# A change to a kernel

A Trainium2 kernel in raw Bass. Each change is traced through the code before it is run; then its result is given, and at the end why.

## The inputs

From the reference program:

~~~python
kernel_name = 'mk_recurrent_d2_jaxref_r4_d43df7'
~~~

The reference program's inputs, by name, type and shape:

~~~text
L0_attn_x: float32 [4, 2048, 256]
L0_attn_Wk: float32 [256, 256]
L0_attn_Wv: float32 [256, 256]
L0_attn_Wr: float32 [256, 256]
L0_attn_Wo: float32 [256, 256]
L0_attn_time_decay: float32 [256]
L0_attn_time_first: float32 [256]
L0_attn_mix_k: float32 [1, 1, 256]
L0_attn_mix_v: float32 [1, 1, 256]
L0_attn_mix_r: float32 [1, 1, 256]
L0_ffn_W1: float32 [256, 1024]
L0_ffn_b1: float32 [1024]
L0_ffn_W2: float32 [1024, 256]
L0_ffn_b2: float32 [256]
L1_attn_W_DQ: float32 [256, 64]
L1_attn_W_UQ: float32 [64, 256]
L1_attn_W_QR: float32 [64, 128]
L1_attn_W_DKV: float32 [256, 64]
L1_attn_W_UK: float32 [64, 256]
L1_attn_W_UV: float32 [64, 256]
L1_attn_W_KR: float32 [256, 8]
L1_attn_W_O: float32 [256, 256]
L1_ffn_W_r: float32 [256, 256]
L1_ffn_W_k: float32 [256, 256]
L1_ffn_W_v: float32 [256, 256]
L1_ffn_mu_r: float32 [256]
L1_ffn_mu_k: float32 [256]
~~~

## The kernel

This version passes the check below. Parts that the changes do not touch are left out, as marked.

~~~python
from contextlib import ExitStack
import numpy as np
import concourse.bass as bass
import concourse.mybir as mybir
F32 = mybir.dt.float32
F16 = mybir.dt.float16
I32 = mybir.dt.int32
ALU = mybir.AluOpType
ACT = mybir.ActivationFunctionType
P = 128
BATCH, SEQ, DIM = 4, 2048, 256
TOKENS = BATCH * SEQ
KT = DIM // P
CH = 512
NCH = TOKENS // CH
CPB = SEQ // CH
TPC = CH // P
INTER = 1024
MT = INTER // P
# ... lines 20 to 37 left out
def layer0(nc, a, x1_d, ident, rows_out, early):
    with ExitStack() as ctx:
        def sb(name, shape, dt=F32):
            return ctx.enter_context(nc.sbuf_tensor(name, shape, dt))
        def sem(name):
            return ctx.enter_context(nc.semaphore(name))
# ... lines 44 to 56 left out
        first = sb("a_first", [P, KT])
# ... lines 58 to 62 left out
        COLUMNS = HID + 1
# ... lines 64 to 67 left out
        scale = sb("a_scale", [P, COLUMNS])
# ... lines 69 to 109 left out
        ps_c = ctx.enter_context(nc.psum_tensor("a_ps2", [P, 2, CH], F32))
# ... lines 111 to 130 left out
        stats_done = sem("a_stats_done")
# ... lines 132 to 138 left out
        xn_high = sem("a_xn_high")
# ... lines 140 to 178 left out
        with nc.Block() as block:
# ... lines 180 to 256 left out
            def _(act):
# ... lines 258 to 260 left out
                act.dma_start(first[:], a["time_first"]).then_inc(small_loaded, 16)
# ... lines 262 to 272 left out
                def weight_high(i):
                    nc.scalar.activation(split[i][:, 0], raw[i], ACT.Copy, scale=scale[:, columns[i]:columns[i] + 1]).then_inc(w_high, 1)
                def xn_of(n, c):
                    s = c % 2
                    if c % CPB == 0:
                        act.wait_ge(consts_set, 2)
                        before = zero_col[:].rearrange("p (h k) o -> p h k o", h=2)
                    else:
                        act.wait_ge(xn_low, n)
                        before = xn_half[:, 1 - s, :, :, CH:CH + 1]
                    act.wait_ge(xt_done, n + 1)
                    nc.scalar.activation(xn_half[:, s, :, :, 0:1], before, ACT.Copy).then_inc(xn_edge, 1)
                    nc.scalar.activation(xn_half[:, s, 0, :, 1:CH + 1], ps_t[:], ACT.Copy, scale=XN_SCALE).then_inc(xn_high, 1)
                def receptance(n):
                    act.wait_ge(r_done, n + 1)
                    act.wait_ge(q_done, n + 1)
                    nc.scalar.activation(sig_r[:], ps_a[:], ACT.Sigmoid, scale=r_unscale).then_inc(sig_done, 1)
                    act.preload_act_table_set("natural_log_exp_and_others")
                def exponential(n, i):
                    e = (e_new, e_old, e_bonus)[i]
                    act.wait_ge(arg_done, 3 * KT * n + KT * (i + 1))
                    nc.scalar.activation(e[:], e[:], ACT.Exp, scale=k_negated if e is e_old else k_unscale).then_inc(exp_done, 1)
                def hidden(n, m):
                    act.wait_ge(hid_mm, MT * n + m + 1)
                    act.wait_ge(hid_low, MT * n + m + 1)
                    nc.scalar.activation(hid[:, m % RING, :], ps_a[:, m % 2, :], ACT.Relu, bias=b_1[:, m:m + 1],
                                         scale=hid_scale).then_inc(hid_done, 1)
                def hidden_high(n, m):
                    act.wait_ge(hid_done, MT * n + m + 1 + 1)
                    nc.scalar.activation(hid_half[:, 0, m], hid[:, m % RING], ACT.Copy).then_inc(hid_high, 1)
                def reciprocal(n):
# ... lines 304 to 306 left out
                    nc.scalar.activation(out_den[:], out_den[:], ACT.Exp, scale=-1.0).then_inc(rden_done, 1)
# ... lines 308 to 310 left out
                def chunk(n, c, following, first=False):
# ... lines 312 to 314 left out
                    if following:
                        xn_of(n + 1, c + 1)
                    exponential(n, 2)
                    highs = 0
                    for m in range(MT):
                        if first and m == MT // 2:
# ... lines 321 to 327 left out
                xn_of(0, 0)
# ... lines 329 to 352 left out
                chunk(0, 0, True, first=True)
                reciprocal(0)
                def body(b, c, left):
# ... lines 356 to 360 left out
                    nc.scalar.activation(rwkv_half[:, 0], rwkv[:], ACT.Copy).then_inc(rwkv_high, 1)
# ... lines 362 to 368 left out
            def _(dve):
                for counts_from_one in (bonus_done, rwkv_done, gate_in_done, prod_done):
                    dve.sem_inc(counts_from_one, 1)
                def layernorm(n, c, turn):
                    dve.wait_ge(x_loaded[c % X], 16 * (turn + 1))
                    for j in range(TPC):
                        nc.vector.bn_stats(stats[:, j, :], x[:, c % X, j, :]).then_inc(stats_done, 1)
                def aggregate():
                    for j in range(TPC):
                        nc.vector.bn_aggr(mv[:, j, :], stats[:, j, :]).then_inc(mv_done, 1)
                def normalise(n, c, first=False):
                    dve.wait_ge(rstd_done, 2 * n + 2)
                    if not first:
# ... lines 382 to 385 left out
                def xn_low_of(n, c):
                    dve.wait_ge(xn_high, n + 1)
                    nc.vector.scalar_tensor_tensor(xn_half[:, c % 2, 1, :, 1:CH + 1], ps_t[:], XN_SCALE, xn_half[:, c % 2, 0, :, 1:CH + 1],
                                                   ALU.mult, ALU.subtract).then_inc(xn_low, 1)
                def weight_low(i):
                    dve.wait_ge(w_high, i + 1)
                    nc.vector.scalar_tensor_tensor(split[i][:, 1], raw[i], scale[:, columns[i]:columns[i] + 1], split[i][:, 0],
# ... lines 393 to 406 left out
                def keys(n):
# ... lines 408 to 421 left out
                    for k in range(KT):
                        nc.vector.tensor_scalar(e_bonus[:, k, :], dist[:, k, :], first[:, k:k + 1], cap[:],
                                                ALU.add, ALU.min).then_inc(arg_done, 1)
                def states(n):
                    dve.wait_ge(exp_done, 3 * n + 1)
                    dve.wait_ge(v_done, n + 1)
                    nc.vector.scalar_tensor_tensor(new_v[:], ps_c[:], unscale[:, WV:WV + 1], e_new[:], ALU.mult, ALU.mult).then_inc(new_done, 1)
# ... lines 429 to 439 left out
                    nc.vector.scalar_tensor_tensor(out_num[:], ps_c[:], unscale[:, WV:WV + 1], e_bonus[:], ALU.mult, ALU.mult).then_inc(bonus_done, 1)
# ... lines 441 to 447 left out
                def sum_squares(t, column):
# ... lines 449 to 453 left out
                    nc.vector.tensor_tensor_reduce(out=sq, in0=t, in1=t, scale=1.0, scalar=0.0, op0=ALU.mult, op1=ALU.add,
                                                   accum_out=sums[:, column:column + 1]).then_inc(squares_done, 1)
                def scales(group, steps):
# ... lines 457 to 459 left out
                    nc.vector.reciprocal(scale[:, group], power[:, group]).then_inc(bound_done, 1)
                    dve.wait_ge(bound_done, steps + 2)
                    nc.vector.tensor_scalar(scale[:, group], scale[:, group], F16_TARGET, None, ALU.mult).then_inc(scale_done, 1)
                dve.wait_ge(mixes_loaded, 16)
                nc.vector.tensor_scalar(one_minus[:], mixes[:], -1.0, 1.0, ALU.mult, ALU.add).then_inc(one_minus_done, 1)
                layernorm(0, 0, 0)
                dve.wait_ge(stats_done, TPC)
                dve.wait_ge(one_minus_done, 1)
                dve.wait_ge(rkv_loaded, 48)
                aggregate()
# ... lines 470 to 474 left out
                normalise(0, 0, first=True)
# ... lines 476 to 481 left out
                xn_low_of(0, 0)
# ... lines 483 to 485 left out
                nc.vector.tensor_scalar(key_scale[:], scale[:, WK:WV], XN_SCALE, None, ALU.mult).then_inc(bound_done, 1)
                dve.wait_ge(bound_done, 5)
                nc.vector.tensor_tensor(unscale[:, WV:VAL], unscale[:, WV:VAL], scale[:, VAL:W1], ALU.mult)
                layernorm(1, 1, 0)
                dve.wait_ge(stats_done, 2 * TPC)
                aggregate()
# ... lines 492 to 503 left out
                nc.vector.tensor_scalar(b_1[:], b_1[:], scale[:, HID:COLUMNS], None, ALU.mult)
                dve.wait_ge(decay_exp, 1)
                nc.vector.tensor_scalar(decay[:], decay[:], key_scale[:], -1.0, ALU.mult, ALU.mult)
                nc.vector.tensor_scalar(first[:], first[:], key_scale[:], None, ALU.mult)
                nc.vector.tensor_scalar(cap[:], key_scale[:], EXP_CAP, None, ALU.mult)
                dve.wait_ge(bound_done, 11)
                nc.vector.tensor_tensor(unscale[:, W1:W2], unscale[:, W1:W2], scale[:, HID:COLUMNS], ALU.mult).then_inc(consts_done, 1)
# ... lines 511 to 515 left out
                layernorm(2, 2, 0)
                dve.wait_ge(stats_done, 3 * TPC)
                aggregate()
# ... lines 519 to 521 left out
                xn_low_of(1, 1)
                normalise(2, 2)
                def body(b, c, left):
# ... lines 525 to 532 left out
                    if left >= 3:
                        layernorm(n + 3, c + 3, b + (c + 3) // X)
                        dve.wait_ge(stats_done, TPC * (n + 3) + TPC)
                    if left >= 1:
                        old_states(n + 1, c + 1)
                    if left >= 3:
                        aggregate()
# ... lines 540 to 543 left out
                    if left >= 2:
                        xn_low_of(n + 2, c + 2)
# ... lines 546 to 555 left out
            def _(pe):
                pe.sem_inc(out_done, 1)
                def products(ps, pairs, first=True, last=True):
                    steps = [(l[h], r[g]) for l, r in pairs for h, g in ((0, 0), (0, 1), (1, 0))]
                    for i, (l, r) in enumerate(steps):
                        mm = nc.tensor.matmul(ps, l, r, start=(first and i == 0), stop=(last and i == len(steps) - 1))
# ... lines 562 to 577 left out
                def projections(n, c, between=None):
# ... lines 579 to 582 left out
                    if between:
                        between()
# ... lines 585 to 587 left out
                    project(ps_c, w_v, c).then_inc(v_done, 1)
# ... lines 589 to 597 left out
                def ffn(n):
                    pe.wait_ge(dist_done, n + 1)
                    for m in range(MT):
                        pe.wait_ge(hid_low, MT * n + m + 1 + RING)
                        for j in range(TPC):
                            mm = products(ps_ffn[:, j, :], [(halves(hid_half, m, slice(j * P, (j + 1) * P)), halves(w_2, m))],
                                          first=(m == 0 and j % 2 == 0), last=(m == MT - 1 and j % 2 == 1))
# ... lines 605 to 652 left out
class RowsOut:
    def __init__(self, ctx, nc):
        self.last = ctx.enter_context(nc.sbuf_tensor("rows_out1", [P, TPC, DIM], F32))
# ... lines 656 to 664 left out
class Early:
    def __init__(self, ctx, nc):
        def sb(name, shape):
            return ctx.enter_context(nc.sbuf_tensor(name, shape, F32, side="right"))
        def sem(name):
            return ctx.enter_context(nc.semaphore(name))
# ... lines 671 to 695 left out
def layer1_projections(nc, a, d, ident, rows_out, early, scales, first):
    with ExitStack() as ctx:
        def sb(name, shape, dt=F32):
            return ctx.enter_context(nc.sbuf_tensor(name, shape, dt))
        def sem(name):
            return ctx.enter_context(nc.semaphore(name))
        QW = DIM + 2 * HEADS * D_R
        XS = CPB
# ... lines 704 to 720 left out
        DQ, DKV, WQ, WUK, WKR, WUV, WR, WK, WO, X, CQ, CKV, Q, K, ATTN = range(15)
# ... lines 722 to 727 left out
        scale = sb("b_scale", [P, ATTN + 1])
# ... lines 729 to 741 left out
        PREVS = 2 * KT + 1
# ... lines 743 to 748 left out
        q_cos = sb("b_qcos", [P, CH])
# ... lines 750 to 753 left out
        kc = sb("b_kc", [P, 2, 2, KT, CH], F16)
        qr = sb("b_qr", [P, 2, 2, CH], F16)
# ... lines 756 to 761 left out
        ps_c = ctx.enter_context(nc.psum_tensor("b_ps2", [P, 2, CH], F32))
        ps_t = ctx.enter_context(nc.psum_tensor("b_ps3", [P, 2, CH], F32))
        ps_val = ps_a[:].rearrange("p a (j d) -> p (a j) d", d=DIM)
        ps_r = ps_b[:].rearrange("p a (j d) -> p (a j) d", d=DIM)
        ps_kv = ps_c[:].rearrange("p a (j d) -> p (a j) d", d=DIM)
# ... lines 767 to 772 left out
        bound_done = sem("b_bound_done")
# ... lines 774 to 776 left out
        stats_done = sem("b_stats_done")
# ... lines 778 to 781 left out
        prev_done = sem("b_prev_done")
        xn_high = sem("b_xn_high")
        xn_low = sem("b_xn_low")
# ... lines 785 to 796 left out
        kc_mm = sem("b_kc_mm")
# ... lines 798 to 804 left out
        kc_high = sem("b_kc_high")
# ... lines 806 to 811 left out
        qr_sum = sem("b_qr_sum")
        qr_high = sem("b_qr_high")
# ... lines 814 to 843 left out
        with nc.Block() as block:
            @block.sync
            def _(sp):
                for s in range(2):
                    sp.sem_inc(stored[s], 16)
                for s in range(2):
                    sp.wait_ge(rows_out.stored[s], 16 * NCH // 2 + 16)
                sp.dma_start(x[:, XS - 1], x_v3[XS - 1]).then_inc(x_loaded[XS - 1], 16)
                sp.dma_start(cos[:], a["cos"]).then_inc(late_loaded, 16)
                sp.dma_start(sin[:], a["sin"]).then_inc(late_loaded, 16)
                sp.dma_start(w_v[:], a["W1vT"].rearrange("(k p) n -> p k n", p=P)).then_inc(late_loaded, 16)
                def store(b, c):
                    n, s, t = count(b, c), c % 2, slice(c * CH, (c + 1) * CH)
                    sp.wait_ge(qc_low, n + 1)
                    for h in range(2):
                        for m in range(KT):
                            sp.dma_start(content[b, m, :, 0:D_H, 0, h, t], qc[:, s, h, m]).then_inc(stored[s], 16)
                    sp.wait_ge(kr_low, n + 1 + 1)
                    for h in range(2):
                        sp.dma_start(rotary[b, D_H:D_QK, :, 1, h, t],
                                     kr[:, s, h:h + 1].to_broadcast([D_R, HEADS, CH])).then_inc(stored[s], 16)
                    sp.wait_ge(kc_low, n + 1)
                    for h in range(2):
                        for m in range(KT):
                            sp.dma_start(content[b, m, :, 0:D_H, 1, h, t], kc[:, s, h, m]).then_inc(stored[s], 16)
                    sp.wait_ge(qr_low, n + 1)
                    for h in range(2):
                        sp.dma_start(d["qk"][b, :, D_H:D_QK, 0, h, t], qr[:, s, h]).then_inc(stored[s], 16)
                    sp.wait_ge(val_done, n + 1 + 1)
                    sp.dma_start(d["v"][b, :, :, c * TPC:(c + 1) * TPC, :].rearrange("g p m e -> p g m e"),
                                 val[:, s].rearrange("p g j h e -> p g j (h e)")).then_inc(stored[s], 16)
                    sp.wait_ge(gate_done, n + 1 + 1)
                    sp.dma_start(gate_v3[n], gate[s][:]).then_inc(rows_out.stored[s], 16)
                def body(b, c, left):
                    n = count(b, c)
                    if left >= XS:
                        sp.wait_ge(xhat_done, TPC * n + TPC)
                        sp.dma_start(x[:, c], x_v3[n + XS]).then_inc(x_loaded[c], 16)
                    store(b, c)
                    if left == CPB - 1:
                        for s in range(2):
                            sp.wait_ge(stored[s], 16 * STORES * CPB // 2 + 16)
                        for part in range(Operands.LOADS):
                            load_group(sp, d, first, 0, 0, part)
                chunks(sp, body)
                for s in range(2):
                    sp.wait_ge(stored[s], 16 * STORES * NCH // 2 + 16)
            @block.gpsimd
            def _(pool):
                for counts_from_one in (kr_low, gate_done):
                    pool.sem_inc(counts_from_one, 1)
                pool.memset(half[:], -0.5).then_inc(consts_set, 1)
                pool.memset(zero_col[:], 0.0).then_inc(consts_set, 1)
                pool.memset(ones[:], 1.0).then_inc(consts_set, 1)
                pool.memset(eps[:], LN_EPS).then_inc(consts_set, 1)
                pool.memset(zeros[:], 0.0).then_inc(consts_set, 1)
                pool.wait_ge(consts_set, 5)
                def rstd_of(n):
                    pool.wait_ge(mv_done, TPC * n + TPC)
                    pool.wait_ge(xhat_done, TPC * n)
                    nc.gpsimd.tensor_tensor(var_eps[:], mv[:, :, 1], eps[:], ALU.add).then_inc(rstd_done, 1)
                    nc.gpsimd.tensor_tensor(shift[:], zeros[:], mv[:, :, 0], ALU.subtract).then_inc(rstd_done, 1)
                    pool.wait_ge(rstd_done, 4 * n + 2)
                    nc.gpsimd.tensor_tensor(rstd[:], var_eps[:], half[:], ALU.pow).then_inc(rstd_done, 1)
                    pool.wait_ge(rstd_done, 4 * n + 3)
                    nc.gpsimd.tensor_tensor(shift[:], shift[:], rstd[:], ALU.mult).then_inc(rstd_done, 1)
                def xr_low_of(n):
                    pool.wait_ge(xr_high, n + 1)
                    nc.gpsimd.tensor_tensor(xr_half[:, 1], x_r[:], xr_half[:, 0], ALU.subtract).then_inc(xr_low, 1)
                rstd_of(0)
                pool.memset(val[:], 0.0).then_inc(consts_set, 1)
                pool.wait_ge(consts_set, 6)
                for s in range(2):
                    pool.memset(val[:, s].rearrange("p g j h e -> p (g j h) e")[:, :, D_H:D_H + 1], 1.0).then_inc(consts_set, 1)
                rstd_of(1)
                xr_low_of(0)
                def body(b, c, left):
                    n, s = count(b, c), c % 2
                    pool.wait_ge(kr_parts, 2 * n + 2)
                    nc.gpsimd.tensor_tensor(k_cos[:], k_cos[:], k_sin[:], ALU.add).then_inc(kr_sum, 1)
                    pool.wait_ge(relu_done, n + 1)
                    nc.gpsimd.tensor_tensor(act_k[:], relu[:], relu[:], ALU.mult).then_inc(act_done, 1)
                    pool.wait_ge(qr_parts, 2 * n + 2)
# ... lines 927 to 936 stand in the diff
                        nc.gpsimd.tensor_tensor(gate[s][:], gate_in[:], gate_sig[:], ALU.mult).then_inc(gate_done, 1)
                chunks(pool, body)
            @block.scalar
            def _(act):
                for counts_from_one in (val_done, sig_done):
                    act.sem_inc(counts_from_one, 1)
                act.wait_ge(weights_loaded, 16 * early.loads)
                for t, column, sq in act_normed:
                    nc.scalar.activation(sq, t, ACT.Square, accum_out=sums[:, column:column + 1]).then_inc(squares_done, 1)
                act.wait_ge(sums_done, 1)
                nc.scalar.activation(roots[:], ps_a[:, 0, 0:NORMS], ACT.Sqrt).then_inc(roots_done, 1)
                def load(name, source):
                    register = act.alloc_register(name)
                    act.load(register, source[0:1].bitcast(I32))
                    return register
                act.wait_ge(bound_done, 12)
                x_scale = load("b_x_scale", scale[:, X:X + 1])
                def normalise(n, c, first=False):
                    act.wait_ge(rstd_done, 4 * n + 4)
                    if not first:
                        act.wait_ge(xt_done, n)
# ... lines 958 to 964 stand in the diff
                    if c % CPB == 0:
                        act.wait_ge(consts_set, 2)
                        before = zero_col[:]
                    else:
                        act.wait_ge(prev_done, PREVS * n)
                        before = edge[:, :, CH:CH + 1]
                    act.wait_ge(mix_done, 2 * KT * n)
                    nc.scalar.activation(edge[:, :, 0:1], before, ACT.Copy).then_inc(prev_done, 1)
                    act.wait_ge(prev_done, PREVS * n + 1)
                    act.wait_ge(bound_done, 15)
                    for i in (1, 0):
# ... lines 976 to 986 stand in the diff
                    nc.scalar.activation(xr_half[:, 0], x_r[:], ACT.Copy).then_inc(xr_high, 1)
                normalise(0, 0, first=True)
                xn_of(0, 0)
                for w, halves, i in parts:
                    nc.scalar.activation(halves[:, 0], w, ACT.Copy, scale=scale[:, i:i + 1]).then_inc(w_high, 1)
                act.wait_ge(scale_done, 1)
# ... lines 993 to 999 stand in the diff
                        act.wait_ge(lat_mm, 2 * n + i + 1)
                        nc.scalar.activation(lat[:, i], ps_a[:, i, :], ACT.Copy, scale=f).then_inc(lat_high, 1)
                latents_high(0)
                def body(b, c, left):
                    n, s = count(b, c), c % 2
                    act.wait_ge(k_mm, n + 1)
                    nc.scalar.activation(relu[:], ps_b[:], ACT.Relu, scale=mix_k_factor).then_inc(relu_done, 1)
# ... lines 1007 to 1020 stand in the diff
                    act.wait_ge(consts_set, 8)
# ... lines 1022 to 1028 stand in the diff
                    act.wait_ge(gate_in_done, n + 1 + 1)
                    nc.scalar.activation(gate_sig[:], gate_in[:], ACT.Sigmoid).then_inc(gate_sig_done, 1)
                chunks(act, body)
            @block.vector
            def _(dve):
                dve.sem_inc(gate_in_done, 1)
                def layernorm(n, c, turn):
                    dve.wait_ge(x_loaded[c % XS], 16 * (turn + 1))
                    for j in range(TPC):
                        nc.vector.bn_stats(stats[:, j, :], x[:, c % XS, j, :]).then_inc(stats_done, 1)
                def aggregate(n):
                    if n:
                        dve.wait_ge(rstd_done, 4 * n - 2)
                    for j in range(TPC):
                        nc.vector.bn_aggr(mv[:, j, :], stats[:, j, :]).then_inc(mv_done, 1)
                def xn_low_of(n):
# ... lines 1045 to 1051 stand in the diff
                        for k in range(KT):
# ... lines 1053 to 1060 stand in the diff
                layernorm(0, 0, 0)
                dve.wait_ge(stats_done, TPC)
                aggregate(0)
                dve.wait_ge(weights_loaded, 16 * early.loads)
                for t, column, sq in normed:
                    nc.vector.tensor_tensor_reduce(out=sq, in0=t, in1=t, scale=1.0, scalar=0.0, op0=ALU.mult, op1=ALU.add,
                                                   accum_out=sums[:, column:column + 1]).then_inc(squares_done, 1)
                dve.wait_ge(roots_done, 1)
                xn_max, room = float(np.sqrt(DIM)), F16_TARGET / X_TARGET
                nc.vector.tensor_scalar(bound[:, 0:X], roots[:, 0:X], 1e-12, None, ALU.max).then_inc(bound_done, 1)
                nc.vector.tensor_scalar(bound[:, X:X + 1], roots[:, X:X + 1], 2.0 * xn_max * room, xn_max * room, ALU.mult, ALU.add).then_inc(bound_done, 1)
                dve.wait_ge(bound_done, 2)
                nc.vector.tensor_scalar(bound[:, CQ:CKV + 1], bound[:, DQ:DKV + 1], xn_max, None, ALU.mult).then_inc(bound_done, 1)
                nc.vector.tensor_scalar(kr_bound[:], bound[:, WKR:WKR + 1], 2.0 * xn_max, None, ALU.mult).then_inc(bound_done, 1)
                dve.wait_ge(bound_done, 4)
                nc.vector.tensor_scalar(bound[:, Q:Q + 1], bound[:, CQ:CQ + 1], bound[:, WQ:WQ + 1], 2.0, ALU.mult, ALU.mult).then_inc(bound_done, 1)
                nc.vector.tensor_scalar(bound[:, K:K + 1], bound[:, CKV:CKV + 1], bound[:, WUK:WUK + 1], 2.0, ALU.mult, ALU.mult).then_inc(bound_done, 1)
                dve.wait_ge(bound_done, 6)
                nc.vector.tensor_tensor(bound[:, K:K + 1], bound[:, K:K + 1], kr_bound[:], ALU.max).then_inc(bound_done, 1)
                nc.vector.tensor_scalar(bound[:, ATTN:], bound[:, CKV:CKV + 1], bound[:, WUV:WUV + 1], None, ALU.mult).then_inc(bound_done, 1)
                dve.wait_ge(bound_done, 8)
                nc.vector.tensor_scalar(power[:].bitcast(I32), bound[:].bitcast(I32), 0x7F800000, None,
                                        ALU.bitwise_and).then_inc(bound_done, 1)
                dve.wait_ge(bound_done, 9)
                nc.vector.reciprocal(scale[:], power[:]).then_inc(bound_done, 1)
                nc.vector.tensor_scalar(inverse[:], power[:], 1.0 / F16_TARGET, None, ALU.mult).then_inc(bound_done, 1)
                dve.wait_ge(bound_done, 11)
                nc.vector.tensor_scalar(scale[:], scale[:], F16_TARGET, None, ALU.mult).then_inc(bound_done, 1)
                dve.wait_ge(bound_done, 12)
                nc.vector.tensor_scalar(mix_prev[:], mixes[:], -1.0, 1.0, ALU.mult, ALU.add).then_inc(bound_done, 1)
                nc.vector.tensor_scalar(mix_now[:], mixes[:], scale[:, X:X + 1], None, ALU.mult).then_inc(bound_done, 1)
                dve.wait_ge(bound_done, 13)
                nc.vector.tensor_scalar(mix_prev[:], mix_prev[:], scale[:, X:X + 1], None, ALU.mult).then_inc(bound_done, 1)
                for weight, operand, result in ((DQ, X, CQ), (DKV, X, CKV), (WQ, CQ, Q), (WUK, CKV, K), (WKR, X, K)):
                    nc.vector.tensor_scalar(factor[:, weight:weight + 1], inverse[:, weight:weight + 1], inverse[:, operand:operand + 1],
                                            scale[:, result:result + 1], ALU.mult, ALU.mult).then_inc(bound_done, 1)
                for weight, operand in ((WUV, CKV), (WR, X), (WK, X)):
                    nc.vector.tensor_scalar(factor[:, weight:weight + 1], inverse[:, weight:weight + 1], inverse[:, operand:operand + 1],
                                            None, ALU.mult).then_inc(bound_done, 1)
                nc.vector.tensor_scalar(scales.score[:], inverse[:, Q:Q + 1], inverse[:, K:K + 1], INV_SQRT, ALU.mult, ALU.mult).then_inc(scale_done, 1)
                nc.vector.tensor_copy(scales.attn[:], scale[:, ATTN:])
                nc.vector.tensor_scalar(scales.out[:], inverse[:, WO:X], inverse[:, ATTN:], None, ALU.mult)
                layernorm(1, 1, 0)
                dve.wait_ge(stats_done, 2 * TPC)
                dve.wait_ge(scale_done, 1)
                aggregate(1)
                for j, (w, halves, i) in enumerate(parts):
                    dve.wait_ge(w_high, j + 1)
                    nc.vector.scalar_tensor_tensor(halves[:, 1], w, scale[:, i:i + 1], halves[:, 0], ALU.mult, ALU.subtract).then_inc(w_low, 1)
                xn_low_of(0)
                mix(0, 0, first=True)
                xk_low_of(0)
                dve.wait_ge(late_loaded, 48)
                def body(b, c, left):
                    n, s, t = count(b, c), c % 2, slice(c * CH, (c + 1) * CH)
                    low = slice(LATENT, 2 * LATENT)
                    for i, column in enumerate((DQ, DKV)):
                        dve.wait_ge(lat_high, 2 * n + i + 1)
                        nc.vector.scalar_tensor_tensor(lat[low, i], ps_a[low, i, :], factor[low, column:column + 1], lat[low, i],
                                                       ALU.mult, ALU.subtract).then_inc(lat_low, 1)
                    dve.wait_ge(kr_low, n + 1)
                    dve.wait_ge(kr_mm, n + 1)
                    for t_k, rows, table in ((k_cos, slice(0, D_R), cos), (k_sin, slice(VW, VW + D_R), sin)):
                        nc.vector.scalar_tensor_tensor(t_k[:], ps_t[rows, 0, :], factor[rows, WKR:WKR + 1], table[rows, t],
                                                       ALU.mult, ALU.mult).then_inc(kr_parts, 1)
                    dve.wait_ge(qc_high, n + 1)
                    nc.vector.scalar_tensor_tensor(qc[:, s, 1], ps_c[:], factor[:, WQ:WQ + 1], qc[:, s, 0],
                                                   ALU.mult, ALU.subtract).then_inc(qc_low, 1)
                    for i, (t_q, table) in enumerate(((q_cos, cos), (q_sin, sin))):
# ... lines 1130 to 1147 stand in the diff
                    nc.vector.tensor_tensor(gate_in[:], ps_kv, sig_r[:], ALU.mult).then_inc(gate_in_done, 1)
                    if left == 0:
                        dve.wait_ge(gate_sig_done, n + 1)
                        dve.wait_ge(rows_out.stored[s], 16 * (NCH // 2 + turns(b, c)) + 16)
                        nc.vector.tensor_tensor(gate[s][:], gate_in[:], gate_sig[:], ALU.mult).then_inc(gate_done, 1)
                chunks(dve, body)
            @block.tensor
            def _(pe):
                pe.wait_ge(consts_set, 3)
                pe.wait_ge(squares_done, NORMS)
                nc.tensor.matmul(ps_a[:, 0, 0:NORMS], ones[:], sums[:], start=True, stop=True).then_inc(sums_done, 1)
                def transposes(n):
                    pe.wait_ge(xhat_done, TPC * n + TPC)
                    for k in range(KT):
                        for j in range(TPC):
                            last = nc.tensor.transpose(ps_t[:, k, j * P:(j + 1) * P], xhat[:, j, k * P:(k + 1) * P], ident[:])
                    last.then_inc(xt_done, 1)
                def products(ps, pairs, terms=((0, 0), (0, 1), (1, 0))):
                    steps = [(l(h), r(g)) for l, r in pairs for h, g in terms]
                    for i, (l, r) in enumerate(steps):
                        mm = nc.tensor.matmul(ps, l, r, start=(i == 0), stop=(i == len(steps) - 1))
                    return mm
                def channels(ps, w, t, columns):
                    return products(ps, [(lambda h, k=k: w[:, h, k, columns], lambda h, k=k: t[:, h, k, :]) for k in range(KT)])
                def tokens(ps, t, w, j):
                    return products(ps, [(lambda h, k=k: t[:, h, k, j * P:(j + 1) * P], lambda h, k=k: w[:, h, k, :]) for k in range(KT)])
                transposes(0)
                pe.wait_ge(roots_done, 1)
                pe.wait_ge(w_low, 3)
                def body(b, c, left):
                    n, s = count(b, c), c % 2
                    pe.wait_ge(val_done, n + 1)
                    pe.wait_ge(xn_low, n + 1)
                    for i, columns in enumerate((LEFT, RIGHT)):
                        channels(ps_a[:, i, :], w_c, xn_half, columns).then_inc(lat_mm, 1)
                    pe.wait_ge(sig_done, n + 1)
                    pe.wait_ge(xk_low, n + 1)
                    pe.wait_ge(w_low, len(parts))
                    for m in range(KT):
                        mm = channels(ps_b[:, m, :], w_k, xk_half, slice(m * P, (m + 1) * P))
                    mm.then_inc(k_mm, 1)
                    channels(ps_t[0:VW + D_R, 0, :], w_kr, xn_half, slice(None)).then_inc(kr_mm, 1)
                    pe.wait_ge(gate_in_done, n + 1)
                    pe.wait_ge(lat_low, 2 * n + 2)
                    both = ((0, 0), (1, 0))
                    for m in range(KT):
                        mm = products(ps_c[:, m, :], [(lambda h: w_q[:, h, m * P:(m + 1) * P], lambda h: lat[:, 0])], both)
                    mm.then_inc(qc_mm, 1)
                    for m in range(2):
                        products(ps_a[:, m, :], [(lambda h: w_q[:, h, DIM + m * P:DIM + (m + 1) * P], lambda h: lat[:, 0])],
                                 both).then_inc(qr_mm, 1)
                    if left >= 1:
                        pe.wait_ge(kr_parts, 2 * n + 2)
                        transposes(n + 1)
                    pe.wait_ge(relu_done, n + 1)
                    pe.wait_ge(xr_low, n + 1)
                    for j in range(TPC):
                        if j == TPC // 2:
                            pe.wait_ge(qc_low, n + 1)
                            for m in range(KT):
                                mm = products(ps_c[:, m, :], [(lambda h: w_uk[:, h, m * P:(m + 1) * P], lambda h: lat[:, 1])], both)
                            mm.then_inc(kc_mm, 1)
                        mm = tokens(ps_r[:, j, :], xr_half, w_r, j)
                    mm.then_inc(r_mm, 1)
                    pe.wait_ge(qr_parts, 2 * n + 2)
                    for j in range(TPC):
                        mm = products(ps_val[:, j, :], [(lambda h: lat[:, 1, j * P:(j + 1) * P], lambda h: w_uv[:, h])], ((0, 0), (0, 1)))
                    mm.then_inc(val_mm, 1)
                    pe.wait_ge(kc_low, n + 1)
                    pe.wait_ge(act_done, n + 1)
                    pe.wait_ge(late_loaded, 48)
                    for j in range(TPC):
                        for k in range(KT):
                            mm = nc.tensor.matmul(ps_kv[:, j, :], act_k[:, k, j * P:(j + 1) * P], w_v[:, k, :],
                                                  start=(k == 0), stop=(k == KT - 1))
                    mm.then_inc(kv_mm, 1)
                chunks(pe, body)
class Operands:
    VPARTS = 4
    LOADS = 4 * GH + VPARTS
# ... lines 1228 to 1245 left out
def attention(nc, d, rows_out, score_scale, first, ahead):
# ... lines 1247 to 1260 left out
        both = [[(c, kt, 0, CH, 0)] for kt in range(TPH * c + 1)]
        tail = [(c, TPH * c + 1, 0, CH - P, P), (c, TPH * high + 1, CH - P, P, CH - P)]
        units = [TPH * high] + list(range(TPH * (c + 1), TPH * high))
        left = units.pop()
# ... lines 1265 to 1303 left out
    with ExitStack() as ctx:
        def sb(name, shape, dt=F32):
            return ctx.enter_context(nc.sbuf_tensor(name, shape, dt))
        def sem(name):
            return ctx.enter_context(nc.semaphore(name))
        slots = (first, Operands(ctx, nc, 1))
# ... lines 1310 to 1327 left out
        with nc.Block() as block:
# ... lines 1329 to 1373 left out
            def _(act):
                unscale = act.alloc_register("c_unscale")
                act.load(unscale, score_scale[0:1, 0:1].bitcast(I32))
                for t in range(N):
# ... lines 1378 to 1380 left out
                    nc.scalar.activation(probs[:, t % NPROB, PARTS[0]], ps_a[:], ACT.Exp, scale=unscale).then_inc(exp_a_done, 1)
                    nc.scalar.activation(probs[:, t % NPROB, PARTS[1]], ps_b[:, t % 2], ACT.Exp, scale=unscale).then_inc(exp_b_done, 1)
# ... lines 1383 to 1487 left out
class Ahead:
# ... lines 1489 to 1492 left out
    def __init__(self, ctx, nc):
        def sb(name, shape):
            return ctx.enter_context(nc.sbuf_tensor(name, shape, F32))
        def sem(name):
            return ctx.enter_context(nc.semaphore(name))
# ... lines 1498 to 1504 left out
def layer1_output(nc, d, scales, ahead, out):
    with ExitStack() as ctx:
        def sb(name, shape, dt=F32):
            return ctx.enter_context(nc.sbuf_tensor(name, shape, dt))
        def sem(name):
            return ctx.enter_context(nc.semaphore(name))
# ... lines 1511 to 1533 left out
        with nc.Block() as block:
# ... lines 1535 to 1565 left out
            def _(act):
                attn_scale = act.alloc_register("d_attn_scale")
                act.load(attn_scale, scales.attn[0:1, 0:1].bitcast(I32))
                for n in range(NCH):
# ... lines 1570 to 1572 left out
                    nc.scalar.activation(attn_t[:, n % HALVES, 0], attn(n % SLOTS), ACT.Copy, scale=attn_scale).then_inc(t_high, 1)
# ... lines 1574 to 1599 left out
def build(nc, a, out):
    d = scratch(nc)
    with ExitStack() as ctx:
# ... lines 1603 to 1609 left out
        first = Operands(ctx, nc, 0)
        layer1_projections(nc, a, d, ident, rows_out, early, scales, first)
        early_ctx.close()
        ahead = Ahead(ctx, nc)
        attention(nc, d, rows_out, scales.score, first, ahead)
# ... lines 1615 to 1621 left out
    return (np.ascontiguousarray(np.tile(t, (HEADS, 1)).astype(np.float32)) for t in (cos, sin))
# ... lines 1623 to 1656 left out
~~~

## The check

Each version is built for the chip and then run in the instruction-level simulator with its race detector on. The run must end, and the outputs must be finite and agree with the reference within bounds. A version can fail by a data race, a semaphore race, a deadlock, NaN or inf, wrong values, a read of memory that it has not written, or a refusal by the build. The simulator fills memory that was never written with NaN and refuses most reads of bytes that still belong to an earlier tile.

## Change 1, to the kernel above

~~~diff
--- before.py
+++ after.py
@@ -927,10 +927,10 @@
                     nc.gpsimd.tensor_tensor(q_cos[:], q_cos[:], q_sin[:], ALU.add).then_inc(qr_sum, 1)
                     pool.wait_ge(kr_high, n + 1)
                     nc.gpsimd.tensor_tensor(kr[:, s, 1, :], k_cos[:], kr[:, s, 0, :], ALU.subtract).then_inc(kr_low, 1)
+                    if left >= 1:
+                        xr_low_of(n + 1)
                     if left >= 2:
                         rstd_of(n + 2)
-                    if left >= 1:
-                        xr_low_of(n + 1)
                     if left >= 1:
                         pool.wait_ge(gate_sig_done, n + 1)
                         pool.wait_ge(rows_out.stored[s], 16 * (NCH // 2 + turns(b, c)) + 16)
@@ -958,7 +958,7 @@
                     for j in range(TPC):
                         nc.scalar.activation(xhat[:, j, :], x[:, c % XS, j, :], ACT.Identity, bias=shift[:, j:j + 1],
                                              scale=rstd[:, j:j + 1]).then_inc(xhat_done, 1)
-                def xn_of(n, c):
+                def xn_of(n, c, between=None):
                     act.wait_ge(xt_done, n + 1)
                     nc.scalar.activation(xn_half[:, 0], ps_t[:], ACT.Copy, scale=x_scale).then_inc(xn_high, 1)
                     edge = prev[:].rearrange("p i k t -> p (i k) t")
@@ -976,11 +976,14 @@
                         for k in range(KT):
                             nc.scalar.activation(prev[:, i, k, 1:CH + 1], ps_t[:, k, :], ACT.Copy,
                                                  scale=mix_prev[:, i, k:k + 1]).then_inc(prev_done, 1)
-                def mixed_high(n, first=False):
+                        if i and between:
+                            between()
+                def xk_high_of(n, first=False):
                     act.wait_ge(mix_done, 2 * KT * n + KT)
                     if not first:
                         act.wait_ge(k_mm, n)
                     nc.scalar.activation(xk_half[:, 0], x_k[:], ACT.Copy).then_inc(xk_high, 1)
+                def xr_high_of(n, first=False):
                     act.wait_ge(mix_done, 2 * KT * n + 2 * KT)
                     if not first:
                         act.wait_ge(r_mm, n)
@@ -993,7 +996,8 @@
                 c_factor, q_factor, k_factor, v_factor, r_factor, mix_k_factor = (
                     load(f"b_factor{i}", factor[:, i:i + 1]) for i in (DQ, WQ, WUK, WUV, WR, WK))
                 ckv_factor = load("b_factor_ckv", factor[:, DKV:DKV + 1])
-                mixed_high(0, first=True)
+                xk_high_of(0, first=True)
+                xr_high_of(0, first=True)
                 normalise(1, 1)
                 def latents_high(n):
                     for i, f in enumerate((c_factor, ckv_factor)):
@@ -1007,14 +1011,15 @@
                     act.wait_ge(stored[s], 16 * STORES * turns(b, c) + 16)
                     act.wait_ge(qc_mm, n + 1)
                     nc.scalar.activation(qc[:, s, 0], ps_c[:], ACT.Copy, scale=q_factor).then_inc(qc_high, 1)
-                    if left >= 1:
-                        xn_of(n + 1, c + 1)
-                    act.wait_ge(kc_mm, n + 1)
-                    nc.scalar.activation(kc[:, s, 0], ps_c[:], ACT.Copy, scale=k_factor).then_inc(kc_high, 1)
+                    def keys_high():
+                        act.wait_ge(kc_mm, n + 1)
+                        nc.scalar.activation(kc[:, s, 0], ps_c[:], ACT.Copy, scale=k_factor).then_inc(kc_high, 1)
+                    if left >= 1:
+                        xn_of(n + 1, c + 1, keys_high)
+                    else:
+                        keys_high()
                     act.wait_ge(kr_sum, n + 1)
                     nc.scalar.activation(kr[:, s, 0, :], k_cos[:], ACT.Copy).then_inc(kr_high, 1)
-                    act.wait_ge(qr_sum, n + 1)
-                    nc.scalar.activation(qr[:, s, 0, :], q_cos[:], ACT.Copy).then_inc(qr_high, 1)
                     act.wait_ge(r_mm, n + 1)
                     nc.scalar.activation(sig_r[:], ps_r, ACT.Sigmoid, scale=r_factor).then_inc(sig_done, 1)
                     act.wait_ge(val_mm, n + 1)
@@ -1022,7 +1027,11 @@
                     nc.scalar.activation(val[:, s, :, :, :, 0:D_H].rearrange("p g j h e -> p g (j h) e"),
                                          ps_val.rearrange("p j (g h e) -> p g j h e", g=GROUPS, h=GH), ACT.Copy, scale=v_factor).then_inc(val_done, 1)
                     if left >= 1:
-                        mixed_high(n + 1)
+                        xk_high_of(n + 1)
+                    act.wait_ge(qr_sum, n + 1)
+                    nc.scalar.activation(qr[:, s, 0, :], q_cos[:], ACT.Copy).then_inc(qr_high, 1)
+                    if left >= 1:
+                        xr_high_of(n + 1)
                         latents_high(n + 1)
                     if left >= 2:
                         normalise(n + 2, c + 2)
@@ -1045,7 +1054,7 @@
                     dve.wait_ge(xn_high, n + 1)
                     nc.vector.scalar_tensor_tensor(xn_half[:, 1], ps_t[:], scale[:, X:X + 1], xn_half[:, 0],
                                                    ALU.mult, ALU.subtract).then_inc(xn_low, 1)
-                def mix(n, c, between=None, first=False):
+                def mix(n, c, first=False):
                     if not first:
                         dve.wait_ge(xr_low, n)
                     for i, t in ((1, x_k), (0, x_r)):
@@ -1053,8 +1062,6 @@
                             dve.wait_ge(prev_done, PREVS * n + 1 + (KT + k + 1 if i == 0 else k + 1))
                             nc.vector.scalar_tensor_tensor(t[:, k, :], ps_t[:, k, :], mix_now[:, i, k:k + 1],
                                                            prev[:, i, k, 0:CH], ALU.mult, ALU.add).then_inc(mix_done, 1)
-                        if i and between:
-                            between()
                 def xk_low_of(n):
                     dve.wait_ge(xk_high, n + 1)
                     nc.vector.tensor_tensor(xk_half[:, 1], x_k[:], xk_half[:, 0], ALU.subtract).then_inc(xk_low, 1)
@@ -1130,18 +1137,22 @@
                         dve.wait_ge(qr_mm, 2 * n + i + 1)
                         nc.vector.scalar_tensor_tensor(t_q[:], ps_a[:, i, :], factor[:, WQ:WQ + 1], table[:, t],
                                                        ALU.mult, ALU.mult).then_inc(qr_parts, 1)
+                    if left >= 1:
+                        xn_low_of(n + 1)
                     dve.wait_ge(kc_high, n + 1)
                     nc.vector.scalar_tensor_tensor(kc[:, s, 1], ps_c[:], factor[:, WUK:WUK + 1], kc[:, s, 0],
                                                    ALU.mult, ALU.subtract).then_inc(kc_low, 1)
+                    if left >= 1:
+                        mix(n + 1, c + 1)
+                    if left >= 2:
+                        layernorm(n + 2, c + 2, b + (c + 2) // XS)
+                    if left >= 1:
+                        xk_low_of(n + 1)
+                    if left >= 2:
+                        dve.wait_ge(stats_done, TPC * (n + 2) + TPC)
+                        aggregate(n + 2)
                     dve.wait_ge(qr_high, n + 1)
                     nc.vector.tensor_tensor(qr[:, s, 1, :], q_cos[:], qr[:, s, 0, :], ALU.subtract).then_inc(qr_low, 1)
-                    if left >= 2:
-                        layernorm(n + 2, c + 2, b + (c + 2) // XS)
-                        dve.wait_ge(stats_done, TPC * (n + 2) + TPC)
-                    if left >= 1:
-                        xn_low_of(n + 1)
-                        mix(n + 1, c + 1, (lambda: aggregate(n + 2)) if left >= 2 else None)
-                        xk_low_of(n + 1)
                     dve.wait_ge(kv_mm, n + 1)
                     dve.wait_ge(sig_done, n + 1 + 1)
                     dve.wait_ge(gate_done, n + 1)
~~~

### Trace

**Step 1. The hunks.**
- Pool body: `xr_low_of(n + 1)` moves ahead of `rstd_of(n + 2)`. Touches `xr_half[:, 1]`, `x_r`, `xr_high`, `xr_low`, `mv`, `shift`, `rstd`, `rstd_done`.
- ACT `xn_of`: gains `between`, called after the `i == 1` pair of `prev` writes. Touches `prev`, `prev_done`, `ps_t`.
- ACT `mixed_high`: splits into `xk_high_of` and `xr_high_of`, with the waits unchanged. The prologue calls both in turn.
- ACT body: the `kc` evacuation of `ps_c` runs inside `xn_of`. The `qr_high` copy moves behind `val_done` and `xk_high_of(n + 1)`.
- DVE `mix`: loses `between`. In the body, `xn_low_of(n + 1)` comes before `kc_low`, then `mix`, `layernorm`, `xk_low_of`, `aggregate`, and last `qr_low`.

**Step 2. Names and operands.** Is any caller left on an old signature? `mix(0, 0, first=True)` passes a keyword that survives, and `xn_of(0, 0)` takes `between=None`. Both printed `mixed_high` calls are replaced. `keys_high` is called within the same trip, so its `n` and `s` are current. No instruction has a new operand; only positions move.

**Step 3. Can ACT stall inside `xn_of`?** Take n = 0. ACT waits `xt_done >= 2`. PE issues `transposes(1)` after the `qr_mm` products, needing `kr_parts >= 2` and `xhat_done >= 2*TPC`, which come from DVE and from the prologue `normalise(1, 1)`. ACT then does the edge copy (`prev_done >= PREVS`, `mix_done >= 2*KT`, both from chunk 0), two `prev` copies, and waits `kc_mm >= 1`.

PE reaches kc after `relu_done >= 1` (earlier on ACT), `xr_low >= 1` (Pool prologue) and `qc_low >= 1`. DVE issues `qc_low` before it blocks on `xn_high`. So `kc_mm` needs nothing that ACT issues after `between()`.

**Step 4. Does DVE block ACT in return?** DVE's order is `qc_low`, `qr_parts`, `xn_low_of(1)` waiting `xn_high >= 2`, then `kc_high >= 1`. ACT raises `xn_high` first in `xn_of`, before the `kc_mm` wait, and `kc_high` next. Then `mix(1)` waits `xr_low >= 1`, already met, and `prev_done >= PREVS + 1 + k + 1` for i = 1. For i = 0 it needs `PREVS + 1 + KT + k + 1`, which ACT supplies after `keys_high`. `keys_high` does not increment `prev_done`, so the counts still name the right copies. No loop closes here.

**Step 5. The later ACT waits, n = 0.** `kr_sum >= 1` comes from Pool after `kr_parts`. `r_mm >= 1` and `val_mm >= 1` need only `xr_low`, `kc_mm`'s predecessors and `qr_parts >= 2`. Then `xk_high_of(1)` waits `mix_done >= 3*KT` and `k_mm >= 1`. DVE's mix lies before any wait on `xk_high`, so that is met. `qr_sum >= 1` comes from Pool before its `kr_high` wait. `xr_high_of(1)` waits `mix_done >= 4*KT` and `r_mm >= 1`. `latents_high(1)` waits `lat_mm >= 3`; PE's next body needs `val_done >= 2` (an initial 1 plus this trip's) and `xn_low >= 2`, both issued. Before that, PE ends trip 0 with `kc_low`, `act_done` and `late_loaded`, none of which waits on a later ACT instruction.

**Step 6. Pool order against `normalise(n + 2)`.** Pool waits `xr_high >= n + 2`, which ACT raises before `normalise`. Then `rstd_of(n + 2)` needs `mv_done >= TPC*(n+3)` and `xhat_done >= TPC*(n+2)`. The latter is `normalise(n + 1)`, one trip back. DVE issues `aggregate(n + 2)` after `xk_low_of(n + 1)`, whose `xk_high` precedes `xr_high` on ACT. DVE does not need `qr_high` for it. `aggregate(2)` at n = 0 waits `rstd_done >= 6`, the first two operations of `rstd_of(1)` from the prologue. In a middle trip n = 3 the value is 18, from `rstd_of(4)` in trip 2. ACT gets `rstd_done >= 4*(n+2)+4`, then `gate_in_done >= n + 2`. DVE reaches that after `qr_high`, already issued, `kv_mm`, `sig_done >= n + 2` and `gate_done >= n + 1`. Pool's gate follows ACT's `gate_sig`.

**Step 7. Last trips.** With left = 1, `rstd_of`, `layernorm`, `aggregate` and `normalise` are skipped together, while `xn_of`, `xn_low_of`, `mix` and the two highs run. With left = 0, `keys_high()` runs directly, DVE goes from `kc_low` to `qr_low`, and `qr_high` is still issued. Every remaining wait still has a producer.

**Step 8. Does delaying `qr_low` expose `q_cos` or `qr`?** DVE next writes `q_cos` and `q_sin` in trip n+1, after its own `qr_low` of trip n. That instruction waited `qr_high >= n + 1`, hence ACT's read, which waited `qr_sum >= n + 1`, hence Pool's reads. The `qr` slot is protected by `stored[s]`, waited on earlier in the same ACT body, and SP stores only after `qr_low >= n + 1`.

**Step 9. Earlier writes of `xn_half[:, 1]`.** PE reads `xn_half` for the latents and kr. ACT's `qc_mm >= n + 1` follows those in PE order, and the TensorE page of the Trainium skill says matmuls complete in program order. DVE inherits this through `xn_high`. Both halves are free when overwritten.

**Step 10. `ps_t` and `prev`.** The next kr product overwrites bank 0 of `ps_t` after `xk_low >= n + 2`. DVE issues all four mix operations and `xn_low` before `xk_low_of`; the PSUM page states that VectorE's queue is strict FIFO. The i = 0 mixes waited on the last `prev` copies, so ACT's reads are done as well.

Is there a new bank collision? ACT's `prev` reads can overlap DVE's `xn_low` and mix reads of `ps_t`. The PSUM page warns that read against read counts too. The old text left `xn_low` just as unordered with those copies once `xn_high` rose, and that version passes under the same detector. The diff adds no new kind of pair: i = 1 mixes beside i = 0 copies were also possible before.

**Step 11. The other buffers.** On `ps_c`, kc follows `qc_low`, kv follows `kc_low`, and the next qc follows `gate_in_done`. `kc_low` reads after `kc_high`. `x_r` and `x_k` are rewritten only after `xr_low >= n + 1` and DVE's own `xk_low` of the chunk before. `xr_half[:, 0]` waits `r_mm`, behind PE's `xr_low`. `stats` is rewritten by `layernorm(n + 2)` one trip after `aggregate(n + 1)`, behind DVE's `qc_high` wait, and `stats_done` is waited on before the new aggregate. `mv` is covered by `rstd_done`.

**Step 12. Weighing.** Each semaphore keeps one producing engine and the same order of increments per trip, so no wait changes its meaning. The riskiest new placement is the `kc_mm` wait inside `xn_of`; PE's `pe.wait_ge(qc_low, n + 1)` closes it, since DVE issues `qc_low` ahead of its new `xn_low_of(n + 1)`. The residual doubt is overlapping `ps_t` reads, which the change does not create. The forecast is a pass.

Verdict before the run: it passes the check (chance of passing: 91 in 100).

### Result

The version failed with a data race.

~~~text
PsumBankConflict: PSUM bank conflict (core 0): Activation READ(b_ps3) and the earlier DVE READ(b_ps3) both use PSUM bank 6, partitions 0-31, and nothing orders them: the earlier instruction is DVE instruction #700 and engine Activation is only synchronized with DVE instructions through #696.
Prior Instruction I-8732 : DVE TensorScalarPtr wait:S[b_xn_high]>=2 out=[dt.float16@b_xnh_set+1024:[[2048, 128], [1, 1024]]] in=[dt.float32@b_ps3_set:[[1024, 128], [1, 1024]], dt.float32@b_scale_set+9:[[15, 128], [1, 1]], dt.float16@b_xnh_set:[[2048, 128], [1, 1024]]] op0=AluOpType.mult reverse0=False op1=AluOpType.subtract reverse1=False apply_transpose=False is_tensor_scalar_addr=False is_scalar_tensor_tensor=True is_tensor_tensor_scan=False negate_second_output=False  update:S[b_xn_low]++1
Current Instruction I-7944 : ACT Activation wait:S[b_bound_done]>=15 out=[dt.float32@b_prev_set+1027:[[2052, 128], [1, 512]]] in=[dt.float32@b_ps3_set:[[1024, 128], [1, 512]], 0, dt.float32@b_mix_prev_set+2:[[4, 128], [1, 1]], 0] func=ActivationFunctionType.Copy  update:S[b_prev_done]++1
~~~

## Trying a fix

The DVE instruction waiting b_xn_high>=2 is `xn_low_of(1)`, reading both banks of `ps_t`. The Activation instruction reads the first half of `ps_t` and writes b_prev_set+1027. With rows of CH+1=513, 2*513+1 places that at i=1, k=0. After `xn_high`, nothing orders this copy against `xn_low`. Previously all four copies preceded `kc_high` and `qr_high` on ACT, and DVE waited for both before `xn_low_of`. The change moves `xn_low_of(n + 1)` ahead of those waits, so step 10's comparison with the old text is wrong. Placing `keys_high` between the pairs also leaves the i=0 copies unordered against the i=1 mixes. A repair must finish all `prev` copies before DVE's first `ps_t` read. One wait in `xn_low_of` covers both overlaps; moving `xn_low_of` behind `kc_low` would not.

~~~diff
--- before.py
+++ after.py
@@ -1052,4 +1052,5 @@
                         nc.vector.bn_aggr(mv[:, j, :], stats[:, j, :]).then_inc(mv_done, 1)
                 def xn_low_of(n):
+                    dve.wait_ge(prev_done, PREVS * n + PREVS)
                     dve.wait_ge(xn_high, n + 1)
                     nc.vector.scalar_tensor_tensor(xn_half[:, 1], ps_t[:], scale[:, X:X + 1], xn_half[:, 0],
~~~

Each chunk raises `prev_done` once for the edge and 2*KT times for copies, which is PREVS, so the wait covers every ACT read of `ps_t` before `xn_low` and the mixes. The new risk is a loop: the i=0 copies follow `kc_mm`, but PE needs only `qc_low` and earlier DVE work there, and `kc_low` is not needed. In the prologue `xn_of(0, 0)` supplies PREVS. A further lost ordering elsewhere is the remaining doubt. Chance of passing: 90 in 100.

The patched version passed the check.

The run reported only the `xn_low` overlap; the one with the i = 1 mixes is read from the code. The patched version passes in the simulator with both closed; it was not run on a chip. It gives up overlap: `xn_low`, and `kc_low` queued behind it, now wait for the i = 0 copies. "A repair must finish" is too strong: ACT's copies could instead wait for `xn_low`, and the i = 0 copies for the i = 1 mixes. Only the order of each mix after its own copy is forced, since the mix reads `prev`. "PE needs only `qc_low` and earlier DVE work" omits `relu_done` and `xr_low`.

## Why change 1 failed

The PSUM page of the Trainium skill decides the case: two engines on one bank and quadrant conflict, reads against reads included. It measured `PSUM_COLLISION` and wrong read data on trn2, so a chip run would be harmed whenever the reads overlap. Before the change, `dve.wait_ge(kc_high, n + 1)` protected them, because ACT raised `kc_high` only after `xn_of` was complete.

The trace in hindsight. Step 10 went wrong. It saw the pair, "ACT's `prev` reads can overlap DVE's `xn_low` and mix reads of `ps_t`", and dismissed it with "The old text left `xn_low` just as unordered" and "The diff adds no new kind of pair". Both claims are false for the body.

The `kc_high` wait, written for `ps_c`, also ordered every `ps_t` read of the next chunk. The prologue is held the same way by `w_high`, raised after `xn_of(0, 0)`.

Both moves are in the diff: the kc activation into `keys_high`, and `xn_low_of` above the wait. Step 4 even traced the new order, `xn_high` and then `kc_high`, but tested it only for deadlock and for the counts of `prev_done`.

Step 12's statement that the change does not create the overlap falls with step 10. Its "no wait changes its meaning" is false too: passing the `kc_high` wait no longer means that ACT's i = 0 `prev` copies are done. Its "Each semaphore keeps one producing engine" is too wide as well, though nothing turned on it: `gate_done` is raised by Pool and, where `left == 0`, by DVE. In the patched version the waits on `prev_done` in `mix` are redundant.

To carry over. When a PSUM access moves ahead of a wait, or the increment that meets the wait moves among another engine's accesses to the same bank and quadrant, list everything that wait ordered, reads against reads included, whatever buffer it was written for.
